# A change to a kernel

A Trainium2 kernel in raw Bass. Each change is traced through the code before it is run; then its result is given, and at the end why.

## The inputs

From the reference program:

~~~python
kernel_name = 'mk_hybrid_d1_jaxref_r8_3f8856'
~~~

The reference program's inputs, by name, type and shape:

~~~text
L0_attn_a_x: float32 [2, 1024, 128]
L0_attn_a_norm_w: float32 [128]
L0_attn_a_in_proj_w: float32 [512, 128]
L0_attn_a_conv_w: float32 [256, 1, 4]
L0_attn_a_conv_b: float32 [256]
L0_attn_a_x_proj_w: float32 [40, 256]
L0_attn_a_dt_proj_w: float32 [256, 8]
L0_attn_a_dt_proj_b: float32 [256]
L0_attn_a_A_log: float32 [256, 16]
L0_attn_a_D: float32 [256]
L0_attn_a_out_proj_w: float32 [128, 256]
L0_attn_b_norm_w: float32 [128]
L0_attn_b_in_proj_w: float32 [772, 128]
L0_attn_b_conv_w: float32 [512, 4]
L0_attn_b_conv_b: float32 [512]
L0_attn_b_dt_bias: float32 [4]
L0_attn_b_A_log: float32 [4]
L0_attn_b_D: float32 [4]
L0_attn_b_ssm_norm_w: float32 [256]
L0_attn_b_out_proj_w: float32 [128, 256]
L0_attn_b_post_norm_w: float32 [128]
L0_attn_b_gate_w: float32 [384, 128]
L0_attn_b_up_w: float32 [384, 128]
L0_attn_b_down_w: float32 [128, 384]
L0_ffn_gate_weight: float32 [8, 128]
L0_ffn_shared_gate_up: float32 [1876, 128]
L0_ffn_shared_down: float32 [128, 938]
L0_ffn_experts_gate_up: float32 [8, 1876, 128]
L0_ffn_experts_down: float32 [8, 128, 938]
~~~

## The kernel

This version passes the check below. Parts that the changes do not touch are left out, as marked.

~~~python
import itertools
from contextlib import ExitStack
import numpy as np
import concourse.bass as bass
from concourse import mybir
F32 = mybir.dt.float32
F32R = mybir.dt.float32r
I32 = mybir.dt.int32
ALU = mybir.AluOpType
ACT = mybir.ActivationFunctionType
AX = mybir.AxisListType
P = 128
# ... lines 13 to 30 left out
TOP = 2
TT = T // P
TILES = NI + 1
RING = 3
GATHERS = 8
SLOT_TILES = (TOP * T + EXPERTS * (P - 1)) // P
HALVES = (INTER // 2 + 1, INTER // 2 - 1)
EW = 2 * GW + 2 * TILES * P
NPRE = (NCH - 1) * TILES
# ... lines 40 to 47 left out
    def sb(self, name, shape, dt=F32, ctx=None):
        return (ctx or self.ctx).enter_context(self.nc.sbuf_tensor(name, shape, dt))
# ... lines 50 to 52 left out
        return self.sb(name, shape, F32, ctx=ctx), rounded
# ... lines 54 to 58 left out
def load_stage(k, d):
# ... lines 60 to 67 left out
    k.ps = k.ctx.enter_context(nc.psum_tensor("ps", [P, 8, CH], F32))
# ... lines 69 to 73 left out
    k.places = k.sb("places", [P, TOP * TT + SLOT_TILES])
# ... lines 75 to 79 left out
    k.xn_rows = nc.dram_tensor("xn_rows", (1 + TOP * T, P), F32, kind="Internal").ap()
    k.token_rows = nc.dram_tensor("token_rows", ((TOP * T + SLOT_TILES * P), P), F32, kind="Internal").ap()
# ... lines 82 to 118 left out
def split_shared(k, pool):
# ... lines 120 to 122 left out
    for a in (0, GU // 2):
        nc.gpsimd.tensor_copy(k.sh_gu[:, 0, a:a + GU // 2], k.raw_gu[:, 1, a:a + GU // 2]).then_inc(k.shared_high, 1)
        yield
    nc.gpsimd.tensor_copy(k.sh_dn[:, :, 0, :], k.raw_dn[:, :, 1, :]).then_inc(k.shared_high, 1)
    yield
    pool.wait_ge(k.shared_high, 3)
    for a in range(0, GU, 475):
        b = min(a + 475, GU)
        nc.gpsimd.tensor_tensor(k.sh_gu[:, 1, a:b], k.raw_gu[:, 1, a:b], k.sh_gu[:, 0, a:b].bitcast(F32),
                                ALU.subtract).then_inc(k.shared_ready, 1)
        yield
    for i in (0, TILES // 2):
        j = i + TILES // 2
        nc.gpsimd.tensor_tensor(k.sh_dn[:, i:j, 1, :], k.raw_dn[:, i:j, 1, :], k.sh_dn[:, i:j, 0, :].bitcast(F32),
                                ALU.subtract).then_inc(k.shared_ready, 1)
        yield
class Norm:
    def __init__(self, k, tag, sem, sq_at, joint_at, plain_at, place, small, loaded=None):
# ... lines 141 to 143 left out
        self.centred, self.squared, self.var_ready, self.joint_log, self.plain_log, self.joint_ready, self.plain_ready, \
            self.kept, self.scaled, self.normed = [sem(f"{tag}_{n}") for n in (
                "centred squared var_ready joint_log plain_log joint_ready plain_ready kept scaled normed").split()]
# ... lines 147 to 214 left out
def mixer_a_stage(k, d):
    nc, ps = k.nc, k.ps
    stage = ExitStack()
    sb = lambda name, shape, dt=F32: k.sb("a_" + name, shape, dt, ctx=stage)
# ... lines 219 to 232 left out
    RING = 4
# ... lines 234 to 256 left out
    w_loaded, taps_loaded, pad_zero, folded, taps_ready, skip_ready, sel_set, a_ready, first_ready, first_read, o_ready, \
        o_read, u_ready, rows_high, rows_kept, rows_done, rest_done, exp_done, log_done, delta_ready, du_ready, \
        z_ready, b_ready, rows_stored, decay_ready, bu_ready, scanned, hc_ready, y_added, yz_ready, \
        x_folded, z_first, next_log, next_rstd, next_normed = [sem(n) for n in (
# ... lines 261 to 263 left out
            "x_folded z_first next_log next_rstd next_normed").split()]
# ... lines 265 to 278 left out
    with stage, nc.Block() as block:
        @block.sync
        def _(sp):
# ... lines 282 to 289 left out
            def save(m):
                s = m % NST * FT
                sp.wait_ge(scanned, (m + 1) * FT)
                sp.dma_start(state[:, s:s + FT].unsqueeze(2), h[:, s % DEPTH:s % DEPTH + FT, CH - 1:CH],
# ... lines 294 to 556 left out
        def _(dve):
            def low_rows(c, bank):
                dve.wait_ge(rows_high, c + 1)
                dve.wait_ge(rows_kept, c + 1)
                return nc.vector.tensor_tensor(rows[32:64, cols(c)], ps[0:32, bank, :],
                                               rows[0:32, cols(c)].bitcast(F32), ALU.subtract)
# ... lines 563 to 571 left out
            def times_b(m):
# ... lines 573 to 582 left out
                nc.vector.tensor_tensor(decayed_in[:, p:p + FT, :], du[:, :, cols(g)],
                                        ps[:, B + i % 2, :].unsqueeze(1).to_broadcast([P, FT, CH]), ALU.mult)\
# ... lines 585 to 611 left out
            nc.vector.tensor_tensor(k.cent[:, :], k.eye[:, :], k.ones[:, :], ALU.subtract).then_inc(k.cent_set, 1)
# ... lines 613 to 620 left out
            for f in range(FT):
                nc.vector.tensor_tensor(w_tap[:, f, :, :], taps[:, f, :, :],
                                        w_in[:, f * P:(f + 1) * P].unsqueeze(1).to_broadcast([P, TAPS, P]), ALU.mult)\
# ... lines 624 to 657 left out
        def _(pool):
# ... lines 659 to 663 left out
            for half in range(2):
# ... lines 665 to 667 left out
                nc.gpsimd.tensor_copy(sel[32 * half:32 * half + 32, :, :],
                                      src.unsqueeze(2).to_broadcast([32, NST, P])).then_inc(sel_set, 1)
# ... lines 670 to 672 left out
            def feed(m):
# ... lines 674 to 679 left out
                nc.gpsimd.tensor_tensor(decayed_in[:, p:p + FT, :], du[:, :, cols(g)],
                                        b_sb[:, i % 2, :].unsqueeze(1).to_broadcast([P, FT, CH]), ALU.mult)\
# ... lines 682 to 697 left out
                        if s == 24:
                            pool.wait_ge(log_done, g + 2)
                            pool.wait_ge(o_read, use(g, DT1) + 1)
                            nc.gpsimd.tensor_tensor(both(delta, g + 1), both(delta, g + 1), both(du, g + 1), ALU.add)\
                                .then_inc(delta_ready, 1)
                        if s == 26:
                            pool.wait_ge(delta_ready, g + 2)
                            nc.gpsimd.tensor_tensor(both(du, g + 1), both(delta, g + 1), both(u, g + 1), ALU.mult)\
                                .then_inc(du_ready, 1)
                    if s == 14:
                        pool.wait_ge(norm.normed, g + 1)
                        nc.gpsimd.tensor_tensor(k.x[:, cols(g)], k.x[:, cols(g)], k.xn[:, cols(g)], ALU.add)\
                            .then_inc(x_folded, 1)
                    if s % 6 == 1:
                        next(shared, None)
            for g in range(NCH):
                half_sequence(g)
            for c in range(NCH - 1):
                pool.wait_ge(next_rstd, c + 1)
                nc.gpsimd.tensor_tensor(k.xn[:, cols(c)], k.xn[:, cols(c)], delta[:, 1, cols(c)], ALU.mult)\
                    .then_inc(next_normed, 1)
    return counters, spent
def ffn_stage(k, d, which, tag, cleared, ready, out=None, logs=None, following=None):
    nc, ps = k.nc, k.ps
    stage, counters = ExitStack(), ExitStack()
    sb = lambda name, shape, dt=F32: k.sb(f"{tag}_{name}", shape, dt, ctx=stage)
    spent = []
    def sems(names):
        made = [k.sem(f"{tag}_{n}", counters) for n in names.split()]
        spent.extend(made)
        return made
    raw_ring, ring = k.twin(tag + "_ring", [P, RING, EW], stage)
    x_hi, x_lo = [sb(n, [P, T], F32R) for n in ("x_hi", "x_lo")]
    prods = sb("prods", [P, 2, TILES * P])
    norm_sq, q_hi = k.twin(tag + "_q_hi", [P, 2, TILES * P], stage)
    norm_rs, q_lo = k.twin(tag + "_q_lo", [P, 2, TILES * P], stage)
    rows, lane_rows = k.twin(tag + "_rows", [P, SLOT_TILES, P], stage)
    work, rounded = k.twin(tag + "_work", [P, T], stage)
    source, back = [sb(n, [P, SLOT_TILES], I32) for n in ("source", "back")]
    share, empty = [sb(n, [P, SLOT_TILES]) for n in ("share", "empty")]
    table = sb("table", [1, 2 * SLOT_TILES + EXPERTS], I32)
    logit, prob, chosen, rank, spare, place = [sb(n, [P, TT, EXPERTS]) for n in
# ... lines 740 to 747 stand in the diff
    past = sb("past", [1, SLOT_TILES, EXPERTS - 1])
    found = sb("found", [1, SLOT_TILES])
    H0 = HALVES[0]
    gates = work[:, 0:2 * H0].rearrange("p (h m) -> p h m", h=2)
    cross = work[:, 2 * H0:2 * H0 + 2 * P].rearrange("p (b m) -> p b m", b=2)
    xt = rounded[:, 2 * H0 + 2 * P:2 * H0 + 6 * P].rearrange("p (v b m) -> p v b m", v=2, b=2)
    tokens = work[:, :].rearrange("p (t m) -> p t m", m=P)
    PAIRS, SLOTS = TOP * TT, SLOT_TILES + 1
    spots = ring[:, RING - 1, 0:3 * PAIRS * SLOTS].rearrange("p (b w j) -> p b w j", b=PAIRS, w=3)
    passed = raw_ring[:, RING - 1, 3 * PAIRS * SLOTS:3 * PAIRS * SLOTS + PAIRS * (SLOTS + 1)]\
        .rearrange("p (b j) -> p b j", b=PAIRS)
    lanes = lane_rows[:, 0:PAIRS, :]
    both = rows[:, 0:PAIRS, :].rearrange("p (a t) m -> p a t m", a=TOP)
    x_loaded = k.gathered
    def gathered(j):
        before = len(range(j % GATHERS, SLOT_TILES, GATHERS))
        return 16 * (j // GATHERS + 1 + which * before)
    w_loaded = sems(" ".join(f"w_loaded{b}" for b in range(RING)))
    out_loaded = sems(" ".join(f"out_loaded{g}" for g in range(NCH)))
    plain_loaded, centred, squared, var_ready, log_done, rstd_ready, normed, x_high, x_low, logits_ready, tokens_turned, \
        tokens_copied, rows_stored, step, exp_ready, chosen_ready, counts_ready, spots_ready, found_ready, \
        source_ready, share_ready, table_ready, w_high, w_ready, g_ready, gu_ready, silu_done, prod_done, high_ready, \
        low_ready, summed, x_added, rest_zero, x_turned, xt_high, xt_low, gates_ready, ups_ready, gates_silu, \
        prods_ready, prods_turned, q_high, q_low, cross_ready, outs_ready, both_ready, tokens_ready, out_added, \
        stored = sems(
            "plain_loaded centred squared var_ready log_done rstd_ready normed x_high x_low logits_ready tokens_turned "
            "tokens_copied rows_stored router_step exp_ready chosen_ready counts_ready spots_ready found_ready "
            "source_ready share_ready table_ready w_high w_ready g_ready gu_ready silu_done prod_done high_ready "
            "low_ready summed x_added rest_zero x_turned xt_high xt_low gates_ready ups_ready gates_silu "
            "prods_ready prods_turned q_high q_low cross_ready outs_ready both_ready tokens_ready out_added "
            "stored")
    if following is not None:
        next_centred, next_squared, next_var, next_loaded, next_log, next_rstd = sems(
            "next_centred next_squared next_var next_loaded next_log next_rstd")
# ... lines 782 to 800 stand in the diff
    L = EXPERTS
    N = TT * EXPERTS
    FOUND = 3 * N
    at = L + TT
    thresholds = k.fc[:, L:at]
    numbers = k.fc[0:1, at:at + SLOT_TILES]
    ring_steps = k.fc[0:1, at + SLOT_TILES:at + SLOT_TILES + EXPERTS - 1]
    at += SLOT_TILES + EXPERTS - 1
    edges = k.fc[:, at:at + SLOTS + 1]
    lane_numbers = k.fc[:, at + SLOTS + 1:]
    def sq(c):
        return norm_sq[:, c // 2, (c % 2) * CH:(c % 2 + 1) * CH]
    def rs(c):
        if c < ready:
            return logs[:, c, :]
        return norm_rs[:, c // 2, (c % 2) * CH:(c % 2 + 1) * CH]
# ... lines 817 to 823 stand in the diff
    def k_of(i):
        return P if i < NI else TAIL
    def wide(v):
        return v[:, :].unsqueeze(2).to_broadcast([P, TT, EXPERTS])
    def down_of(ring, place):
        return ring[:, place, 2 * GW:EW].rearrange("p (i h m) -> p i h m", i=TILES, h=2)
    with stage, nc.Block(no_gpsimd_drain=True) as block:
        @block.sync
        def _(sp):
            def load_expert(n):
                place = (n - 1) % RING
                low, dn, done = raw_ring[:, place, GW:2 * GW], down_of(raw_ring, place), w_loaded[place]
                sp.dma_start(low[:, 0:INTER], d["gu"][n - 1, :, 0:INTER]).then_inc(done, 16)
                sp.dma_start(low[:, INTER:GW], d["gu"][n - 1, :, INTER:GW]).then_inc(done, 16)
                sp.dma_start(dn[:, :, 1, :], d["dn"][n, :, :].rearrange("(i p) m -> p i m", p=P)).then_inc(done, 16)
            sp.dma_start(plain_dn[:, :, :], d["dn"][0, :, :].rearrange("(i p) m -> p i m", p=P)).then_inc(plain_loaded, 16)
            load_expert(1)
            load_expert(2)
            for used in cleared:
                sp.sem_clear(used)
            for c in range(NCH):
                sp.wait_ge(tokens_copied, c + 1)
                for a in range(TOP):
                    r = 1 + a * T + c * CH
                    sp.dma_start(k.xn_rows[r:r + CH, :].rearrange("(t p) m -> p t m", p=P),
                                 tokens[:, 4 * c:4 * c + 4, :]).then_inc(rows_stored, 16)
            sp.wait_ge(found_ready, 1)
            load_expert(3)
            sp.wait_ge(table_ready, 1)
            for n in range(RING + 1, EXPERTS + 1):
                at = 2 * SLOT_TILES + n - RING
                first = sp.value_load(table[0:1, at:at + 1], min_val=1, max_val=SLOT_TILES)
                sp.wait_ge(summed, first + NPRE)
                load_expert(n)
            sp.wait_ge(sent, sent_before + 16 * SLOT_TILES)
            for g in range(NCH):
                for a in range(TOP):
                    r = a * T + g * CH
                    sp.dma_start(both[:, a, 4 * g:4 * g + 4, :],
                                 k.token_rows[r:r + CH, :].rearrange("(t p) m -> p t m", p=P))\
                        .then_inc(out_loaded[g], 16)
            if following is not None:
                sp.dma_start(following.w_in[:, :], d["w_inB"]).then_inc(next_loaded, 16)
# ... lines 867 to 878 left out
        def _(pool):
# ... lines 880 to 885 left out
            def split_part(n, part):
# ... lines 887 to 894 left out
                if part == 2:
                    pool.wait_ge(w_high, 2 * n - 1)
                    nc.gpsimd.tensor_tensor(low, raw, high.bitcast(F32), ALU.subtract)
                if part == 3:
                    pool.wait_ge(w_high, 2 * n)
                    nc.gpsimd.tensor_tensor(dn[:, :, 1, :], raw_dn[:, :, 1, :], dn[:, :, 0, :].bitcast(F32),
                                            ALU.subtract).then_inc(w_ready, 1)
# ... lines 902 to 904 left out
            pool.wait_ge(rows_stored, 16 * TOP * NCH)
# ... lines 906 to 916 left out
            for j in range(SLOT_TILES):
                pool.wait_ge(outs_ready, j + 1)
# ... lines 919 to 924 left out
            for g in range(NCH):
                pool.wait_ge(out_loaded[g], 16 * TOP)
# ... lines 927 to 929 left out
            if following is not None:
# ... lines 931 to 935 left out
                nc.gpsimd.tensor_tensor(following.w_tap[:, :, :], following.w_tap[:, :, :],
                                        following.w_in[:, a:a + P].unsqueeze(1).to_broadcast([P, TAPS, P]), ALU.mult)\
                    .then_inc(following.weighed, 1)
        @block.tensor
        def _(pe):
            def centre(c):
                nc.tensor.matmul(ps[:, CENT[c], :], k.cent[:, :], k.x[:, cols(c)], start=True, stop=True)\
                    .then_inc(centred, 1)
            def variance(c):
                pe.wait_ge(squared, c - ready + 1)
                nc.tensor.matmul(ps[:, VAR[c], :], k.ones[:, :], sq(c), start=True, stop=True)\
                    .then_inc(var_ready, 1)
            def logits_of(c):
                if c >= done:
                    pe.wait_ge(normed, c + 1 - done)
                for t in range(4 * c, 4 * c + 4):
                    last = nc.tensor.matmul(ps[:, R, t * EXPERTS:(t + 1) * EXPERTS], k.xn[:, t * P:(t + 1) * P],
                                            k.w_gate[:, :], start=True, stop=True)
                last.then_inc(logits_ready, 1)
            def turn_tokens(c):
                if c:
                    pe.wait_ge(tokens_copied, c)
                for t in range(4):
                    last = nc.tensor.transpose(ps[:, XT, t * P:(t + 1) * P],
                                               k.xn[:, (4 * c + t) * P:(4 * c + t + 1) * P], k.eye[:, :])
                last.then_inc(tokens_turned, 1)
            def product(out, w_hi, w_lo, v_hi, v_lo, start, stop):
                nc.tensor.matmul(out, w_hi, v_hi, start=start, stop=False)
                nc.tensor.matmul(out, w_hi, v_lo, start=False, stop=False)
                return nc.tensor.matmul(out, w_lo, v_hi, start=False, stop=stop)
            def gate_up(q):
                c, i = divmod(q, TILES)
                xs = (x_hi[:, cols(c)], x_lo[:, cols(c)])
                pe.wait_ge(x_low, c + 1)
                if logs is None and q == 1:
                    pe.wait_ge(normed, 1)
                if logs is not None and q == 1:
                    pe.wait_ge(log_done, 2)
                if logs is not None and q == 2:
                    pe.wait_ge(normed, NCH)
                if q >= 2:
                    pe.wait_ge(prod_done, q - 1)
                if split(q - 2):
                    pe.wait_ge(low_ready, split(q - 2))
# ... lines 980 to 986 stand in the diff
                        .then_inc(g_ready, 1)
                    a += NI * P
                    product(up_at(q, P), k.sh_gu[:, 0, a:a + P], k.sh_gu[:, 1, a:a + P], *xs, True, True)\
                        .then_inc(gu_ready, 1)
                else:
                    a, m = 2 * NI * P, UT + TAIL
                    product(ps[0:m, G + q % 2, :], k.sh_gu[:, 0, a:a + m], k.sh_gu[:, 1, a:a + m], *xs, True, True)\
                        .then_inc(g_ready, 1)
            def down(q):
                c, i = divmod(q, TILES)
                if q == TILES:
                    pe.wait_ge(tokens_copied, NCH)
                if q == 2 * TILES:
                    pe.wait_ge(x_added, 1)
                if q < PLAIN:
                    pe.wait_ge(prod_done, q + 1)
                    nc.tensor.matmul(ps[:, SUMS[c], :], plain_dn[:, i, :], p_at(norm_sq, q, P),
                                     start=(i == 0), stop=(i == TILES - 1)).then_inc(summed, 1)
                    return
                pe.wait_ge(low_ready, split(q + 1))
                product(ps[:, SUMS[c], :], k.sh_dn[:, i, 0, :], k.sh_dn[:, i, 1, :],
                        p_at(q_hi, q, P), p_at(q_lo, q, P), i == 0, i == TILES - 1).then_inc(summed, 1)
            def count():
                pe.wait_ge(chosen_ready, 1)
                flat = chosen[:, :, :].rearrange("p t e -> p (t e)")
                nc.tensor.matmul(ps[:, R, N:2 * N], k.masks[:, 0, :], flat, start=True, stop=True)
                nc.tensor.matmul(ps[:, R, 2 * N:3 * N], k.one[:, :], flat, start=True, stop=True)\
                    .then_inc(counts_ready, 1)
            def find_tokens():
                pe.wait_ge(spots_ready, 1)
                for b in range(PAIRS):
                    last = nc.tensor.matmul(ps[:, R, FOUND:FOUND + 3 * SLOTS], lanes[:, b, :],
                                            spots[:, b, :, :].rearrange("p w j -> p (w j)"),
                                            start=(b == 0), stop=(b == PAIRS - 1))
                last.then_inc(found_ready, 1)
            def turn_products(j):
                pe.wait_ge(prods_ready, 2 * j + 2)
                if j:
                    pe.wait_ge(q_low, 2 * j)
                for i in range(TILES):
                    m = LAST_ROWS if i == NI and j else P
                    last = nc.tensor.transpose(ps[0:m, TR + i // 4, (i % 4) * P:(i % 4 + 1) * P],
# ... lines 1029 to 1035 left out
            def down_tile(j):
                place = ring_place(j)
                pe.wait_ge(q_low, 2 * j + 2)
                if j:
                    pe.wait_ge(outs_ready, j)
# ... lines 1041 to 1053 left out
                    pe.wait_ge(x_added, 2)
                if j == 1:
                    pe.wait_ge(x_added, 3)
                nc.tensor.transpose(ps[:, XB if j else XB0, 0:P], rows[:, j, :], k.eye[:, :]).then_inc(x_turned, 1)
            def expert_of(j):
                experts = pe.value_load(table[0:1, j:j + 1], min_val=1, max_val=EXPERTS)
                place = ring_place(j)
                pe.wait_ge(w_ready, experts)
                pe.wait_ge(xt_low, j + 1)
                return place
            def expert_half(j, place, half):
                for up in range(2):
                    a, m = (half * 2 * HALVES[0]) + up * HALVES[half], HALVES[half]
                    out = ps[:, 2 * half + up, 0:m]
                    w_hi, w_lo = in_ring(place, a, a + m), in_ring(place, GW + a, GW + a + m)
                    nc.tensor.matmul(out, xt[:, 0, j % 2, :], w_hi, start=True, stop=False)
                    nc.tensor.matmul(out, xt[:, 0, j % 2, :], w_lo, start=False, stop=False)
                    nc.tensor.matmul(out, xt[:, 1, j % 2, :], w_hi, start=False, stop=True)\
                        .then_inc(ups_ready if up else gates_ready, 1)
            def first_tile():
                pe.wait_ge(table_ready, 1)
                place = expert_of(0)
                pe.wait_ge(prod_done, NPRE)
                expert_half(0, place, 0)
                down(NPRE - 1)
                expert_half(0, place, 1)
            def tile(j):
                turn_row(j)
                if j >= 2:
                    down_tile(j - 2)
                turn_products(j - 1)
                place = expert_of(j)
                for half in range(2):
                    expert_half(j, place, half)
            for c in range(ready, NCH):
                centre(c)
            if logs is None:
                logits_of(0)
                variance(3)
            else:
                logits_of(0)
                variance(2)
# ... lines 1096 to 1116 stand in the diff
            for j in range(1, SLOT_TILES):
                tile(j)
            down_tile(SLOT_TILES - 2)
            turn_products(SLOT_TILES - 1)
            gate_up(NPRE)
            gate_up(NPRE + 1)
            down_tile(SLOT_TILES - 1)
            def turn_rows(g):
                pe.wait_ge(both_ready, g + 1)
                if g >= 2:
                    pe.wait_ge(out_added, g - 1)
                for t in range(4):
                    last = nc.tensor.transpose(ps[:, LAST[g], t * P:(t + 1) * P], both[:, 0, 4 * g + t, :],
                                               k.eye[:, :])
                last.then_inc(tokens_ready, 1)
            for q in range(NPRE + 2, NQ):
                gate_up(q)
                if q == NQ - 1:
                    turn_rows(0)
                down(q - 2)
            turn_rows(1)
            down(NQ - 2)
            down(NQ - 1)
            turn_rows(2)
            turn_rows(3)
            if following is not None:
                def centre_next(c):
                    pe.wait_ge(out_added, c + 1)
                    nc.tensor.matmul(ps[:, NEXT_CENT[c], :], k.cent[:, :], k.x[:, cols(c)], start=True, stop=True)\
                        .then_inc(next_centred, 1)
                def variance_next(c):
                    pe.wait_ge(next_squared, c + 1)
                    nc.tensor.matmul(ps[:, NEXT_VAR[c], :], k.ones[:, :], work[:, cols(c)], start=True, stop=True)\
                        .then_inc(next_var, 1)
                centre_next(0)
                centre_next(1)
                variance_next(0)
                centre_next(2)
                variance_next(1)
                centre_next(3)
                pe.wait_ge(following.weighed, 1)
                following.first_channel(pe, 0)
# ... lines 1159 to 1162 left out
        def _(act):
# ... lines 1164 to 1187 left out
            def high(q):
                m = k_of(q % TILES)
                act.wait_ge(prod_done, q + 1)
                if 4 <= q < NPRE:
                    act.wait_ge(summed, q - 3)
                if q >= NPRE:
                    act.wait_ge(summed, SLOT_TILES + max(NPRE, q - 3))
# ... lines 1195 to 1200 left out
            def crossed(j):
                act.wait_ge(summed, NPRE + j + 1)
# ... lines 1203 to 1241 left out
            for q in range(NPRE):
                if q == NPRE - 1:
# ... lines 1244 to 1250 left out
                if PLAIN < q < NPRE - 1:
# ... lines 1252 to 1256 left out
            act.wait_ge(rows_stored, 16 * TOP * NCH)
            act.wait_ge(share_ready, 1)
            turned(0)
            high(NPRE - 1)
# ... lines 1261 to 1264 left out
            silu(NPRE)
            crossed(SLOT_TILES - 1)
            for q in range(NPRE + 1, NQ):
# ... lines 1268 to 1296 left out
        def _(dve):
            count = [0]
            def then(ins):
                count[0] += 1
                ins.then_inc(step, 1)
            def settled():
                dve.wait_ge(step, count[0])
# ... lines 1304 to 1306 left out
            def x_rest(c):
                dve.wait_ge(x_high, c + 1)
                nc.vector.tensor_tensor(x_lo[:, cols(c)], k.xn[:, cols(c)], x_hi[:, cols(c)].bitcast(F32),
                                        ALU.subtract).then_inc(x_low, 1)
            def softmax():
                dve.wait_ge(logits_ready, NCH)
                logits = ps[:, R, 0:N].rearrange("p (t e) -> p t e", e=EXPERTS)
                then(nc.vector.tensor_reduce(top[:, :], logits, AX.X, ALU.max))
                settled()
                then(nc.vector.tensor_tensor(logit[:, :, :], logits, wide(top), ALU.subtract))
                then(nc.vector.memset(keep[:, :, :], 1.0))
                settled()
                then(nc.vector.memset(keep[:, :, 0:1], 0.0))
                dve.wait_ge(exp_ready, 1)
                then(nc.vector.tensor_reduce(den[:, :], prob[:, :, :], AX.X, ALU.add))
                settled()
                then(nc.vector.reciprocal(den[:, :], den[:, :]))
                settled()
                then(nc.vector.tensor_tensor(prob[:, :, :], prob[:, :, :], wide(den), ALU.mult))
            def choose(left, n):
                settled()
                then(nc.vector.tensor_reduce(best[:, n, :], left[:, :, :], AX.X, ALU.max))
                yield
                settled()
                then(nc.vector.tensor_tensor(rank[:, :, :], left[:, :, :], wide(best[:, n, :]), ALU.is_ge))
                yield
                settled()
                then(nc.vector.tensor_tensor(rank[:, :, :], rank[:, :, :],
                                             k.fc[:, 0:L].unsqueeze(1).to_broadcast([P, TT, EXPERTS]), ALU.mult))
                yield
                settled()
                then(nc.vector.tensor_reduce(first_max[:, :], rank[:, :, :], AX.X, ALU.max))
                yield
                settled()
                then(nc.vector.tensor_tensor(hits[:, n, :, :], rank[:, :, :], wide(first_max), ALU.is_equal))
                yield
            def route():
                yield from choose(prob, 0)
                settled()
                then(nc.vector.scalar_tensor_tensor(out=spare[:, :, :], in0=hits[:, 0, :, :], scalar=-4.0,
                                                    in1=prob[:, :, :], op0=ALU.mult, op1=ALU.add))
                yield
                yield from choose(spare, 1)
                settled()
                nc.vector.tensor_tensor(chosen[:, :, :], hits[:, 0, :, :], hits[:, 1, :, :], ALU.add)\
                    .then_inc(chosen_ready, 1)
                then(nc.vector.scalar_tensor_tensor(out=den[:, :], in0=best[:, 0, :], scalar=1e-8, in1=best[:, 1, :],
                                                    op0=ALU.add, op1=ALU.add))
                yield
                settled()
                then(nc.vector.reciprocal(den[:, :], den[:, :]))
                yield
                settled()
                then(nc.vector.tensor_tensor(weights[:, :, :], best[:, :, :],
                                             den[:, :].unsqueeze(1).to_broadcast([P, TOP, TT]), ALU.mult))
                yield
                settled()
                then(nc.vector.tensor_copy(weight_hi[:, :, :], weights[:, :, :]))
                yield
                settled()
                then(nc.vector.tensor_tensor(weight_lo[:, :, :], weights[:, :, :], weight_hi[:, :, :].bitcast(F32),
                                             ALU.subtract))
                yield
                dve.wait_ge(chosen_ready, 1)
                dve.wait_ge(counts_ready, 1)
                then(nc.vector.tensor_copy(total[:, :, :],
                                           ps[:, R, 2 * N:3 * N].rearrange("p (t e) -> p e t", e=EXPERTS)))
                yield
                settled()
                then(nc.vector.tensor_tensor_scan(upto[:, :, :].rearrange("p e t -> p (e t)"),
                                                  keep[:, :, :].rearrange("p e t -> p (e t)"),
                                                  total[:, :, :].rearrange("p e t -> p (e t)"), 0.0, ALU.mult, ALU.add))
                yield
                settled()
                then(nc.vector.tensor_tensor(more[:, :, :], upto[:, :, TT - 1:TT].to_broadcast([P, EXPERTS, TT]),
                                             thresholds.unsqueeze(1).to_broadcast([P, EXPERTS, TT]), ALU.is_gt))
                yield
                settled()
                then(nc.vector.tensor_reduce(tiles[:, :], more[:, :, :], AX.X, ALU.add))
                then(nc.vector.tensor_tensor(place[:, :, :], ps[:, R, N:2 * N].rearrange("p (t e) -> p t e", e=EXPERTS),
                                             chosen[:, :, :], ALU.subtract))
                yield
                settled()
                then(nc.vector.tensor_tensor_scan(tiles_upto[:, :], k.one[:, 0:EXPERTS], tiles[:, :], 0.0,
                                                  ALU.mult, ALU.add))
                then(nc.vector.tensor_tensor(upto[:, :, :], upto[:, :, :], total[:, :, :], ALU.subtract))
                yield
                settled()
                then(nc.vector.tensor_tensor(tiles[:, :], tiles_upto[:, :], tiles[:, :], ALU.subtract))
                yield
                settled()
                then(nc.vector.scalar_tensor_tensor(out=upto[:, :, :],
                                                    in0=tiles[:, :].unsqueeze(2).to_broadcast([P, EXPERTS, TT]),
                                                    scalar=float(P), in1=upto[:, :, :], op0=ALU.mult, op1=ALU.add))
                yield
                settled()
                then(nc.vector.tensor_tensor(place[:, :, :], place[:, :, :],
                                             upto[:, :, :].rearrange("p e t -> p t e"), ALU.add))
                yield
                settled()
                then(nc.vector.tensor_tensor(hit_place[:, :, :, :], hits[:, :, :, :],
                                             place[:, :, :].unsqueeze(1).to_broadcast([P, TOP, TT, EXPERTS]), ALU.mult))
                yield
                settled()
                then(nc.vector.tensor_reduce(slot_f[:, :, :], hit_place[:, :, :, :], AX.X, ALU.add))
                yield
            def locate():
# ... lines 1414 to 1430 stand in the diff
                    if part == 0:
                        settled()
                    where = lane[:, :, :].rearrange("p a t -> p (a t)")[:, part * n:(part + 1) * n]
                    then(nc.vector.tensor_tensor(lanes[:, part * n:(part + 1) * n, :],
# ... lines 1435 to 1440 stand in the diff
                then(nc.vector.tensor_tensor(spots[:, :, 2, :], once, pairs(weight_lo, SLOTS).bitcast(F32), ALU.mult))
                yield
                settled()
                nc.vector.tensor_tensor(spots[:, :, 0, :], once,
                                        k.places[:, 0:PAIRS].unsqueeze(2).to_broadcast([P, PAIRS, SLOTS]), ALU.mult)\
                    .then_inc(spots_ready, 1)
                yield
            def fill_table():
                shape = [1, SLOT_TILES, EXPERTS - 1]
                then(nc.vector.tensor_tensor(past[:, :, :], numbers.unsqueeze(2).to_broadcast(shape),
                                             tiles[0:1, 1:EXPERTS].unsqueeze(1).to_broadcast(shape), ALU.is_ge))
                yield
                settled()
                then(nc.vector.tensor_reduce(found[:, :], past[:, :, :], AX.X, ALU.add))
                yield
                settled()
                then(nc.vector.tensor_scalar(found[:, :], found[:, :], 1.0, None, ALU.add))
                then(nc.vector.tensor_tensor(past[:, :, :], past[:, :, :],
                                             ring_steps.unsqueeze(1).to_broadcast(shape), ALU.mult))
                yield
                settled()
                then(nc.vector.tensor_copy(table[:, 0:SLOT_TILES], found[:, :]))
                yield
                settled()
                then(nc.vector.tensor_reduce(found[:, :], past[:, :, :], AX.X, ALU.add))
                nc.vector.tensor_copy(table[:, 2 * SLOT_TILES:], tiles[0:1, :])
                yield
                settled()
                nc.vector.tensor_copy(table[:, SLOT_TILES:2 * SLOT_TILES], found[:, :]).then_inc(table_ready, 1)
                yield
            def find_sources():
                dve.wait_ge(found_ready, 1)
                V, HI, LO = [ps[:, R, FOUND + w * SLOTS:FOUND + w * SLOTS + SLOT_TILES] for w in range(3)]
                nc.vector.tensor_copy(source[:, :], V).then_inc(source_ready, 1)
                then(nc.vector.tensor_copy(share[:, :], HI))
                then(nc.vector.scalar_tensor_tensor(out=empty[:, :], in0=V, scalar=0.5, in1=k.places[:, PAIRS:],
                                                    op0=ALU.is_lt, op1=ALU.mult))
                settled()
                then(nc.vector.scalar_tensor_tensor(out=back[:, :], in0=V, scalar=-1.0, in1=empty[:, :],
                                                    op0=ALU.add, op1=ALU.add))
                nc.vector.tensor_tensor(share[:, :], share[:, :], LO, ALU.add).then_inc(share_ready, 1)
            def product(q):
# ... lines 1483 to 1490 left out
                if split(q - 2):
                    dve.wait_ge(low_ready, split(q - 2))
                if 4 <= q < PLAIN:
                    dve.wait_ge(summed, q - 3)
                to = p_at(norm_sq, q, m) if q < PLAIN else up_at(q, m)
                nc.vector.tensor_tensor(to, gate_at(q, m), up, ALU.mult).then_inc(prod_done, 1)
            def low(q):
                m = k_of(q % TILES)
                dve.wait_ge(high_ready, split(q + 1))
                nc.vector.tensor_tensor(p_at(q_lo, q, m), up_at(q, m), p_at(q_hi, q, m).bitcast(F32), ALU.subtract)\
                    .then_inc(low_ready, 1)
            def add(c):
                done = (c + 1) * TILES
                dve.wait_ge(summed, done if done <= NPRE else done + SLOT_TILES)
                nc.vector.tensor_tensor(k.x[:, cols(c)], k.x[:, cols(c)], ps[:, SUMS[c], :], ALU.add)\
                    .then_inc(x_added, 1)
            def evac(j):
                for half in range(2):
# ... lines 1509 to 1511 left out
                    last = nc.vector.tensor_tensor(q_lo[:, j % 2, a], ps[:, TR + half, 0:n],
                                                   q_hi[:, j % 2, a].bitcast(F32), ALU.subtract)
                    if half:
                        a = slice(NI * P, TILES * P)
                        last = nc.vector.tensor_tensor(q_hi[UT:UT + TAIL, j % 2, a], ps[0:TAIL, TR + 1, n:CH],
                                                       q_hi[0:TAIL, j % 2, a].bitcast(F32), ALU.subtract)
                    last.then_inc(q_low, 1)
            def finish(j):
                dve.wait_ge(cross_ready, j + 1)
                nc.vector.scalar_tensor_tensor(out=rows[:, j, :], in0=ps[:, Y2, 0:P], scalar=share[:, j:j + 1],
                                               in1=cross[:, j % 2, :], op0=ALU.mult, op1=ALU.add)\
                    .then_inc(outs_ready, 1)
            def turned(j):
                dve.wait_ge(xt_high, j + 1)
                nc.vector.tensor_tensor(xt[:, 1, j % 2, :], ps[:, XB if j else XB0, 0:P],
                                        xt[:, 0, j % 2, :].bitcast(F32), ALU.subtract).then_inc(xt_low, 1)
# ... lines 1528 to 1552 left out
            for q in range(NPRE):
                if q == NPRE - 1:
                    low(q - 1)
                product(q)
                if PLAIN < q < NPRE - 1:
# ... lines 1558 to 1564 left out
                if q == SOURCES:
# ... lines 1566 to 1569 left out
            low(NPRE - 1)
            dve.wait_ge(prod_done, NPRE)
            dve.wait_ge(summed, PLAIN)
# ... lines 1573 to 1577 left out
            product(NPRE)
            finish(SLOT_TILES - 1)
            for q in range(NPRE + 1, NQ):
# ... lines 1581 to 1609 left out
        sb = lambda name, shape: k.sb("b_" + name, shape, F32, ctx=ctx)
# ... lines 1611 to 1624 left out
def mixer_b_stage(k, d, spent, logs, given):
    nc, ps = k.nc, k.ps
    stage = ExitStack()
    sb = lambda name, shape, dt=F32: k.sb("b_" + name, shape, dt, ctx=stage)
# ... lines 1629 to 1642 left out
    dt, dt_log, dta, dt_end, e_end = [sb(n, [P, TT, HEADS]) for n in "dt dt_log dta dt_end e_end".split()]
# ... lines 1644 to 1657 left out
    var_kept, plain_ready, normed, out_weighed, masks_set, raw_kept, rot_ready, rot_read, shift_ready, conv_step, pool_conv, \
# ... lines 1659 to 1661 left out
        [sem(n) for n in (
# ... lines 1663 to 1665 left out
            "x_end_ready y_summed ds_ready kept_ready state_ready yd_ready yz_ready squared ms_ready ms_saved").split()]
    scaled = given.scaled
    raw_ready = [given.first_raw] + [sem(f"raw_ready{i}") for i in (1, 2)]
    out_ready, log_done, rms_ready, out_scaled, res_done, x_folded, n_squared, n_ready, n_log, n_done, scaled_in, high_x, \
        low_x, mlp_loaded, mlp_weights, g_ready, u_ready, gate_done, prod_done, high_ready, \
        low_ready, tile_summed, x_added, next_ready, next_read = [sem("m_" + n) for n in (
            "out_ready log_done rms_ready out_scaled res_done x_folded n_squared n_ready n_log n_done scaled_in high_x "
            "low_x mlp_loaded mlp_weights g_ready u_ready gate_done prod_done high_ready "
            "low_ready tile_summed x_added next_ready next_read").split()]
# ... lines 1675 to 1711 left out
    with stage, nc.Block() as block:
# ... lines 1713 to 2104 left out
        def _(pool):
# ... lines 2106 to 2116 left out
            def make_steps(c):
                if c >= 2:
                    pool.wait_ge(e_ready, c - 1)
                for steps, part in ((steps_hi, dta_hi), (steps_lo, dta_lo)):
                    nc.gpsimd.tensor_tensor(steps[:, c % 2, :, :],
                                            k.masks[:, 0, :].unsqueeze(1).to_broadcast([P, HEADS, P]),
                                            part[:, c, :].bitcast(F32).unsqueeze(2).to_broadcast([P, HEADS, P]),
# ... lines 2124 to 2140 left out
            nc.gpsimd.tensor_tensor(w_lo[:, :], w_raw[:, :], w_hi[:, :].bitcast(F32), ALU.subtract).then_inc(mlp_weights, 1)
            for c in range(TT):
# ... lines 2143 to 2147 left out
                nc.gpsimd.tensor_tensor(x_dt[:, c % 2, :, :],
                                        toks[:, c % 2, 0:2 * P].rearrange("p (h q) -> p h q", h=HEADS),
                                        dt[:, c, :].unsqueeze(2).to_broadcast([P, HEADS, HD]), ALU.mult)\
# ... lines 2151 to 2158 left out
        def _(dve):
# ... lines 2160 to 2171 left out
            def dt_bias():
                dve.wait_ge(dt_ready, 1)
                nc.vector.tensor_tensor(dt[:, :, :], ps[:, ROT + NCH % 2, 0:TT * HEADS].rearrange("p (t h) -> p t h", h=HEADS),
                                        head_rows[:, 0, :].unsqueeze(1).to_broadcast([P, TT, HEADS]), ALU.add)\
                    .then_inc(dt_step, 1)
            def decays():
# ... lines 2178 to 2184 left out
                nc.vector.tensor_tensor(dta[:, :, :], dt[:, :, :],
                                        neg_a[:, :].unsqueeze(1).to_broadcast([P, TT, HEADS]), ALU.mult)\
# ... lines 2187 to 2190 left out
                nc.vector.tensor_tensor(dta_lo[:, :, :], dta[:, :, :], dta_hi[:, :, :].bitcast(F32), ALU.subtract)\
                    .then_inc(dta_ready, 1)
            def prepare(c):
# ... lines 2194 to 2202 left out
                nc.vector.tensor_tensor(mix[:, c % 2, :, :], ps[:, D, :].rearrange("p (h i) -> p h i", h=HEADS),
                                        gram[:, c % 2, :].unsqueeze(1).to_broadcast([P, HEADS, P]), ALU.mult)\
# ... lines 2205 to 2208 left out
                nc.vector.tensor_tensor(x_end[:, c % 2, :, :], ps[:, TR, 0:2 * P].rearrange("p (h q) -> p h q", h=HEADS),
                                        dt_end[:, c, :].unsqueeze(2).to_broadcast([P, HEADS, HD]), ALU.mult)\
                    .then_inc(x_end_ready, 1)
                dve.wait_ge(into_ready, c + 1)
                nc.vector.tensor_tensor(c_in[:, c % 2, :, :], ps[:, E, :].rearrange("p (h i) -> p h i", h=HEADS),
                                        cT[:, ts].unsqueeze(1).to_broadcast([P, HEADS, P]), ALU.mult)\
# ... lines 2215 to 2250 left out
            def low_of_x(p):
                dve.wait_ge(high_x, p + 1)
                nc.vector.tensor_tensor(part_of_x(1, p), xp[:, PIECES[p]], part_of_x(0, p).bitcast(F32), ALU.subtract)\
                    .then_inc(low_x, 1)
            def low(q):
                dve.wait_ge(high_ready, q + 1)
                nc.vector.tensor_tensor(p_at(1, q), ps[:, U[q % 3], :], p_at(0, q).bitcast(F32), ALU.subtract)\
# ... lines 2258 to 2326 left out
def layout(i):
# ... lines 2328 to 2372 left out
    m["places"] = np.concatenate([1 + np.arange(TOP * TT) * P + row, 1 + TOP * T + np.arange(SLOT_TILES) * P + row],
# ... lines 2374 to 2386 left out
~~~

## The check

Each version is built for the chip and then run in the instruction-level simulator with its race detector on. The run must end, and the outputs must be finite and agree with the reference within bounds. A version can fail by a data race, a semaphore race, a deadlock, NaN or inf, wrong values, a read of memory that it has not written, or a refusal by the build. The simulator fills memory that was never written with NaN and refuses most reads of bytes that still belong to an earlier tile.

## Change 1, to the kernel above

~~~diff
--- before.py
+++ after.py
@@ -740,8 +740,7 @@
                                                "logit prob chosen rank spare place".split()]
     hits, hit_place = [sb(n, [P, TOP, TT, EXPERTS]) for n in ("hits", "hit_place")]
     top, den, first_max = [sb(n, [P, TT]) for n in "top den first_max".split()]
-    best, weights, slot_f, tiles_below, lane = [sb(n, [P, TOP, TT]) for n in
-                                                "best weights slot_f tiles_below lane".split()]
+    best, weights, slot_f, below, lane = [sb(n, [P, TOP, TT]) for n in "best weights slot_f below lane".split()]
     weight_hi, weight_lo = [sb(n, [P, TOP, TT], F32R) for n in ("weight_hi", "weight_lo")]
     total, upto, keep, more = [sb(n, [P, EXPERTS, TT]) for n in "total upto keep more".split()]
     tiles, tiles_upto = [sb(n, [P, EXPERTS]) for n in ("tiles", "tiles_upto")]
@@ -782,19 +781,20 @@
     sent = k.outputs_sent
     sent_before = 16 * SLOT_TILES * which
     G, R, XT = 0, 6, 5
-    UPS = (2, 3, 7)
+    UPS, LATE_UPS = (2, 3, 7), (2, 3, 6)
     SUMS = (4, 5, 4, 4)
     LAST = (5, 6, 5, 6)
     XB0, XB, TR, Y2 = 5, 4, 5, 7
     NEXT_CENT, NEXT_VAR = (0, 1, 2, 3), (7, 4, 5, 6)
     NQ = NCH * TILES
     LAST_ROWS = UT + 2
-    PLAIN, COUNT, FIND, SOURCES = 19, 7, 20, 20
+    PLAIN, COUNT, FIND, SOURCES = 19, 7, 19, 19
     done = 0 if logs is not None else ready
     CENT = (0, 1, 2, 3) if logs is None else (0, 1, 7, 4)
     VAR = (5, 6, 7, 4) if logs is None else (5, 6, 3, 1)
+    WHOLE = 1.5 * 2.0 ** 23
     def pace(q):
-        return 0 if q <= 3 else 5 if q < 9 else 1 if q < PLAIN else 3
+        return 0 if q <= 3 else 5 if q < 9 else 2 if q == 9 else 1 if q < PLAIN else 3
     plain_dn = prods[:, 1, :].rearrange("p (i m) -> p i m", i=TILES)
     def split(n):
         return max(0, n - PLAIN)
@@ -817,7 +817,7 @@
     def gate_at(q, m):
         return prods[0:m, 0, (q % 2) * CH:(q % 2 + 1) * CH]
     def up_at(q, m):
-        return ps[0:m, UPS[q % 3], :]
+        return ps[0:m, UPS[q % 3] if q < NPRE else LATE_UPS[q % 3], :]
     def p_at(half, q, m):
         n = (q if q < NPRE else q + 2) % 4
         return half[0:m, n // 2, (n % 2) * CH:(n % 2 + 1) * CH]
@@ -980,7 +980,7 @@
                 if q == NPRE:
                     pe.wait_ge(prods_ready, 2 * SLOT_TILES)
                 if q == NPRE + 2:
-                    pe.wait_ge(outs_ready, SLOT_TILES)
+                    pe.wait_ge(q_low, 2 * SLOT_TILES)
                 if i < NI:
                     a = i * P
                     product(ps[:, G + q % 2, :], k.sh_gu[:, 0, a:a + P], k.sh_gu[:, 1, a:a + P], *xs, True, True)\
@@ -1096,21 +1096,22 @@
                 variance(3)
             turn_tokens(0)
             pe.wait_ge(k.shared_ready, 6)
-            pe.wait_ge(plain_loaded, 16)
             for q in range(NPRE):
                 gate_up(q)
                 if q < 3:
                     logits_of(1 + q)
                 if 0 < q < NCH:
                     turn_tokens(q)
-                if q == COUNT:
-                    count()
                 if q == FIND:
                     find_tokens()
                 if q == NPRE - 1:
                     turn_row(0)
+                if q == 2:
+                    pe.wait_ge(plain_loaded, 16)
                 if q >= 2:
                     down(q - 2)
+                if q == COUNT:
+                    count()
             down(NPRE - 2)
             first_tile()
             pe.wait_ge(share_ready, 1)
@@ -1414,17 +1415,13 @@
                 def pairs(v, n):
                     return v[:, :, :].rearrange("p a t -> p (a t)").unsqueeze(2).to_broadcast([P, PAIRS, n])
                 settled()
-                then(nc.vector.tensor_tensor(passed, pairs(slot_f, SLOTS + 1),
-                                             edges.unsqueeze(1).to_broadcast([P, PAIRS, SLOTS + 1]), ALU.is_ge))
-                yield
-                settled()
-                then(nc.vector.tensor_reduce(tiles_below[:, :, :].rearrange("p a t -> p (a t)"), passed, AX.X, ALU.add))
-                yield
-                settled()
-                then(nc.vector.scalar_tensor_tensor(out=lane[:, :, :], in0=tiles_below[:, :, :], scalar=-float(P),
+                then(nc.vector.tensor_scalar(below[:, :, :], slot_f[:, :, :], 1.0 / P, -(P - 1) / (2.0 * P), ALU.mult,
+                                             ALU.add))
+                settled()
+                then(nc.vector.tensor_scalar(below[:, :, :], below[:, :, :], WHOLE, -WHOLE, ALU.add, ALU.add))
+                settled()
+                then(nc.vector.scalar_tensor_tensor(out=lane[:, :, :], in0=below[:, :, :], scalar=-float(P),
                                                     in1=slot_f[:, :, :], op0=ALU.mult, op1=ALU.add))
-                then(nc.vector.tensor_tensor(spots[:, :, 0, :], passed[:, :, 0:SLOTS], passed[:, :, 1:SLOTS + 1],
-                                             ALU.subtract))
                 yield
                 for part in range(4):
                     n = PAIRS // 4
@@ -1435,6 +1432,14 @@
                                                  lane_numbers.unsqueeze(1).to_broadcast([P, n, P]),
                                                  where.unsqueeze(2).to_broadcast([P, n, P]), ALU.is_equal))
                     yield
+                then(nc.vector.tensor_tensor(passed, pairs(slot_f, SLOTS + 1),
+                                             edges.unsqueeze(1).to_broadcast([P, PAIRS, SLOTS + 1]), ALU.is_ge))
+                yield
+                settled()
+                then(nc.vector.tensor_tensor(spots[:, :, 0, :], passed[:, :, 0:SLOTS], passed[:, :, 1:SLOTS + 1],
+                                             ALU.subtract))
+                yield
+                settled()
                 once = spots[:, :, 0, :].bitcast(F32)
                 then(nc.vector.tensor_tensor(spots[:, :, 1, :], once, pairs(weight_hi, SLOTS).bitcast(F32), ALU.mult))
                 yield
~~~

### Trace

1. The hunks in order.
   - `tiles_below` becomes `below`, same shape.
   - `LATE_UPS = (2, 3, 6)` is added. FIND and SOURCES go from 20 to 19, `WHOLE` is added, and `pace(9)` goes from 1 to 2.
   - `up_at` uses LATE_UPS for q >= NPRE, so bank 6 replaces bank 7.
   - At q == NPRE+2 the PE wait changes from `outs_ready` to `q_low`.
   - The `plain_loaded` wait moves to q == 2, and `count()` moves behind `down(q - 2)`.
   - In `locate`, a rounding trick replaces the reduce over `passed`, and `passed` and `spots` are built after `lanes`.

2. Sizes. `shared_ready` reaches 6, which is two halves of sh_dn plus four pieces of at most 475 columns. TILES is even, so TILES = 8, NPRE = 24 and NQ = 32 fit, taking NCH = 4 from the four-entry tables.

3. Bank 6 as a late up bank. Late q with q%3 == 2 are 26 and 29.
   - Earlier users of bank 6 are R and `TR + i // 4` for i = 4..7. R's last read precedes `share_ready`, which PE awaits before the tiles.
   - The last turned products are read by `evac`. Its DVE subtraction also needs the high part, and `q_low` rises twice per j. `pe.wait_ge(q_low, 2 * SLOT_TILES)` therefore covers it.
   - Reuse at q = 29 waits `low_ready` for split(27) = 8, which covers low(19..26).
   - `LAST[1] = 6`: `turn_rows(1)` follows `down(29)`, which waits split(30) = 11, so low(29) is done. Bank 6 closes.

4. Did the removed `outs_ready` wait protect anything else?
   - Bank 7 (Y2) is no longer written by gate_up after the tiles. Its next writer, `variance_next(0)`, follows `out_added`, which rests on all rows having been sent.
   - q_hi row reuse has its own wait in `high`: `summed >= SLOT_TILES + max(NPRE, q - 3)`. Closed.

5. `plain_loaded`. The first reader of `plain_dn` is `down(0)`, issued at q = 2 just behind the moved wait. Closed.

6. `count()` after `down(5)`.
   - `down(5)` needs prod_done 6, which gate_up(7) already required.
   - Steps before `chosen_ready`: choose 5, spare 1, choose 5, so it falls in step 12. Paces give 5, 10, 15 at q = 4, 5, 6.
   - The DVE wait on `counts_ready` is step 17, at q = 7. By then PE has only down(5) in front of count. No cycle.

7. FIND = 19. `route` has 26 yields. The old `locate` had 3 + 4 + 2 = 9; the new one has 1 + 4 + 1 + 1 + 1 + 1 = 9. `spots_ready` is therefore step 35.
   - New pace: 25 by q = 8, 27 by q = 9, 35 by q = 17. PE asks at q = 19. No hang shows.
   - `load_expert(3)` overwrites place 2 only after `found_ready`, so after PE has read `spots` and DVE has read `passed`.

8. Legality of the new operands. `below` is SBUF fp32, with immediates and two ops. It is written before it is read, and `settled()` stands between the steps. `passed` is written, settled, then read; `spots[:, :, 0]` is settled before `once` reads it. No ordering fault.

9. What value does `below` hold? With slot s = 128k + r, s/128 - 127/256 lies from k - 0.496 (r = 0) to k + 0.496 (r = 127). Adding 1.5·2^23 rounds to an integer and subtracting it gives k. So `below` = k and lane = s - 128k, in 0..127. Is s based at 0? `tiles` is exclusive (`tiles_upto - tiles`), `upto` has `total` taken off, and `place` subtracts `chosen` from the partition count. The first slot is 0, given an inclusive mask.

10. What did the old `tiles_below` hold? It was the sum over all SLOTS + 1 entries of `slot_f >= edges[j]`. The edge constants are in left-out lines, but the other use fixes them: `spots` column j is `passed[j] - passed[j+1]`, and `find_sources` reads columns 0..SLOT_TILES-1 as tiles 0, 1, .... For a slot of tile k to be 1 in column k, edges 0..k are passed and edge k+1 is not. The count is then k + 1, not k. For slot 0, column 0 needs passed[0] = 1, so the old sum was 1.

11. Could the sum still be k? Then a slot of tile 0 would pass no edge and have no column, losing its token; the passing kernel would be wrong. A descending list would make the differences negative. So the old lane was s - 128(k+1), in -128..-1: slot 0 gave -128, slot 127 gave -1, slot 300 (k = 2) gave 300 - 384 = -84.

12. Which constant is compared? `lanes` is `is_equal` of `lane_numbers` with `where`. `lane_numbers` is broadcast to P columns and must have matched -128..-1 one value per lane in the passing version. No hunk touches `k.fc` or `layout`. The new lanes are 0, 127 and 44 for slots 0, 127 and 300. None equals any of -128..-1, so every entry of `lanes` is 0.

13. Following it on. `find_tokens` multiplies zero `lanes` with finite `spots`, so V, HI and LO are 0.
    - `source` = 0 for every slot, `share` = 0, `empty` = places (V < 0.5 everywhere), `back` = places - 1.
    - The `places` tail is `1 + TOP * T + ...`, so `back` names only rows from TOP*T up, the spare rows for empty slots. Rows are distinct, so the scatter stays legal, its count is unchanged, and `sent` still completes.

14. Rows 0..TOP*T-1 of `token_rows`, an Internal DRAM tensor, are then written by nobody in the printed code. SP still reads `k.token_rows[r:r + CH, :]` with r = a*T + g*CH into `both`. `turn_rows` transposes these through PE and they are added into `k.x`. Unwritten memory is NaN in the simulator, so the first FFN stage reads NaN from those rows. Any initial fill of `token_rows` would be in left-out lines; with zeros there, the failure would be wrong values instead.

15. Ranking. The bank, wait and pace changes all close. The lane offset of 128 is certain on every schedule. All expert rows go to the spare rows, and the token rows are read without having been written. The forecast is NaN from those rows, with finite wrong values as the alternative if they had been filled.

Verdict before the run: it produces NaN or inf (chance of passing: 8 in 100).

### Result

The version produced NaN or inf.

~~~text
NonfiniteError: token_rows has 65536 nan elements, 100%
~~~

## Trying a fix

Steps 10 to 14 found it: zero `lanes` send all rows to spare places, so a CH-row load, 512 * 128 = 65536 elements, reads `token_rows` unwritten. `below` must hold tile number plus one; correcting its addend leaves the unprinted constants and the rounding intact.

~~~diff
--- before.py
+++ after.py
@@ -1416,5 +1416,5 @@
                     return v[:, :, :].rearrange("p a t -> p (a t)").unsqueeze(2).to_broadcast([P, PAIRS, n])
                 settled()
-                then(nc.vector.tensor_scalar(below[:, :, :], slot_f[:, :, :], 1.0 / P, -(P - 1) / (2.0 * P), ALU.mult,
+                then(nc.vector.tensor_scalar(below[:, :, :], slot_f[:, :, :], 1.0 / P, (P + 1) / (2.0 * P), ALU.mult,
                                              ALU.add))
                 settled()
~~~

The addend 129/256 puts slot 128k + r within 0.497 of k + 1, so the rounding gives k + 1 and `lane` is again r - 128, the old value. Instruction and semaphore counts stay as they were. The remaining risks are whether the first addition rounds to fp32 before the second, and a fault in banks or pacing that the NaN hid; both look small. Chance of passing: 88 in 100.

The patched version passed the check.

The run confirms that an addend of 129/256 restores the origin that the unchanged lane constants expect, and that the simulator rounds to fp32 between the two additions of `WHOLE`; the patched version was not run on a chip. The patch cures the fault. It adds no wait and gives up no part of the change. Taking a further `float(P)` off `lane` would mend it as well.

## Why change 1 failed

The deciding rule is in the code: `is_equal` needs `lane` to be counted from the origin of `lane_numbers`. Before the change the sum over `passed` supplied it, because that sum counted the edge at a tile's own start as well. The passing run bears this origin out. A chip would be harmed too: no token would reach its slot, and stale rows would be added to `k.x` (not run).

The trace in hindsight. Steps 10 to 12 decided it. They rested on left-out edge and lane constants, and the patched version's pass bears their origin out. The message settles step 14's doubt about an initial fill: every element of that load was NaN.

Recounted and holding: bank 6 for q = 26 and 29, `split(27)` = 8, `split(30)` = 11, `counts_ready` at step 17. Step 7 miscounts: `locate` ends with three yields after the four parts in the old version and five in the new, so it has 10 yields before (3 + 4 + 3) and after (1 + 4 + 5). `spots_ready` is therefore step 36, reached at q = 18 rather than step 35 at q = 17. PE asks at q = 19, so the step's conclusion of no hang stands, and the run ended.

The sizes in step 2, the inclusive mask in step 9 and the pace loop in step 7 rest on inference from left-out lines. The patched version showed no second fault.

To carry over. When a count over a threshold table is replaced by a rounding formula, compute both for the first and last slot of a tile and compare the origin with the unchanged constants that the result must equal.
